# A change to a kernel

A Trainium2 kernel in raw Bass. Each change is traced through the code before it is run; then its result is given, and at the end why.

## The inputs

The reference program's inputs, by name, type and shape:

~~~text
x: float32 [8, 512, 2048]
ctx_4096: float32 [8, 512, 2048]
L0_ffn_W: float32 [2048, 2048]
L0_ffn_bias: float32 [2048]
L0_ffn_A: float32 [16, 16, 2048]
L0_ffn_Bf: float32 [16, 2048, 16]
L0_ffn_coeffs: float32 [16]
L0_ffn_scales: float32 [16]
~~~

## The kernel

This version passes the check below. Parts that the changes do not touch are left out, as marked.

~~~python
from contextlib import ExitStack
import numpy as np
import concourse.bass as bass
from concourse import mybir
F32 = mybir.dt.float32
F16 = mybir.dt.float16
I32 = mybir.dt.int32
ALU = mybir.AluOpType
ACT = mybir.ActivationFunctionType
AX = mybir.AxisListType
T = 128
BATCH, L, D = 8, 512, 2048
TB = L // T
WC = 512
CH = 256
CHUNKS = D // CH
N = BATCH * CHUNKS
SUB = CH // T
XB, VB, LB = 3, 2, 5
LAG, KQ, WR = 14, 4, 3
PW, PREPARED = 4, 8
TOPK = int(2 * np.log(L))
KEPT2 = TOPK - 8
NEG = -3.0e38
EPS = 1e-5
ROWS = BATCH * L
TILES = ROWS // T
OT = D // T
DB = D // T
EXPERTS, RANK = 16, 16
# ... lines 31 to 36 stand in the diff
LINKS, TILE_LINKS = 12, 9
def position_order():
    p = np.arange(T)
    return np.concatenate([p, 2 * T - 1 - p, 2 * T + p, L - 1 - p])
def transform_matrices():
    half = 2 * T
    at, lag = np.arange(T) + 0.5, np.arange(half)
    even, odd = np.arange(0, T, 2), np.arange(1, T, 2)
    cyc = 2 * np.pi * np.concatenate([even, odd]) / half
    neg = 2 * np.pi * (np.arange(T) + 0.5) / half
    nyquist = np.sin(np.pi * at)
# ... lines 48 to 64 stand in the diff
        return
    engine.wait_ge(sem, value)
def wait_apart(nc, engine, sem, value, cell):
    at_least(engine, sem, value)
    nc.vector.memset(cell, 0.0)
def inverse_root(nc, dve, veps, root, sq, out, gain, link, base):
    nc.vector.tensor_scalar(root.bitcast(I32), veps.bitcast(I32), -0.5, float(ROOT_BITS), ALU.mult, ALU.add
                            ).then_inc(link, 1)
    for i in range(3):
        last = i == 2
        at = base + 4 * i
        dve.wait_ge(link, at + 1)
        nc.vector.tensor_tensor(sq, root, root, ALU.mult).then_inc(link, 1)
        dve.wait_ge(link, at + 2)
        nc.vector.tensor_tensor(sq, sq, veps, ALU.mult).then_inc(link, 1)
        dve.wait_ge(link, at + 3)
        factor = gain if last else 1.0
        nc.vector.tensor_scalar(sq, sq, -0.5 * factor, 1.5 * factor, ALU.mult, ALU.add).then_inc(link, 1)
        dve.wait_ge(link, at + 4)
        op = nc.vector.tensor_tensor(out if last else root, root, sq, ALU.mult)
        if last:
            return op
        op.then_inc(link, 1)
def inverse_root_of_tile(nc, dve, veps, root, sq, out, gain, link, base):
    nc.vector.tensor_scalar(root.bitcast(I32), veps.bitcast(I32), -0.5, float(ROOT_BITS), ALU.mult, ALU.add
                            ).then_inc(link, 1)
    for i in range(3):
        last = i == 2
        factor = gain if last else 1.0
        at = base + 3 * i
        dve.wait_ge(link, at + 1)
        nc.vector.tensor_scalar(sq, root, root, veps, ALU.mult, ALU.mult).then_inc(link, 1)
        dve.wait_ge(link, at + 2)
        nc.vector.tensor_scalar(sq, sq, -0.5 * factor, 1.5 * factor, ALU.mult, ALU.add).then_inc(link, 1)
        dve.wait_ge(link, at + 3)
        op = nc.vector.tensor_scalar(out if last else root, sq, root, None, ALU.mult)
        if last:
            return op
        op.then_inc(link, 1)
class Shared:
    def __init__(self, nc, ctx, x, values, consts):
        sb = lambda name, shape, dt=F32: ctx.enter_context(nc.sbuf_tensor(name, shape, dt))
        sem = lambda name: ctx.enter_context(nc.semaphore(name))
# ... lines 108 to 118 stand in the diff
        self.ident_in = sem("ident_in")
        self.const_in = [sem(f"const_in{i}") for i in range(2)]
        self.x_in = [sem(f"x_in{i}") for i in range(XB)]
        self.v_in = [sem(f"v_in{i}") for i in range(VB)]
        self.last_in = [sem(f"last_in{i}") for i in range(LB)]
    def load_x(self, sp, n):
        sp.dma_start(self.xs[n % XB][:, :, :], chunk_of(self.x, n)).then_inc(self.x_in[n % XB], 16)
    def load_v(self, sp, n):
        sp.dma_start(self.vs[n % VB][:, :, :], chunk_of(self.values, n)).then_inc(self.v_in[n % VB], 16)
        sp.dma_start(self.last[n % LB][:, :], last_row_of(self.values, n).partition_broadcast(T)
                     ).then_inc(self.last_in[n % LB], 16)
# ... lines 130 to 136 stand in the diff
def chunk_of(dram, n):
    return dram[n // CHUNKS, :, columns_of(n)].rearrange("(k p) d -> p k d", p=T)
def parts_of(dram, n):
    return dram[n // CHUNKS, :, :, columns_of(n)].rearrange("k p d -> p k d")
def last_row_of(dram, n):
# ... lines 142 to 149 stand in the diff
    with ExitStack() as ctx:
        sb = lambda name, shape, dt=F32: ctx.enter_context(nc.sbuf_tensor(name, shape, dt))
        sem = lambda name: ctx.enter_context(nc.semaphore(name))
# ... lines 153 to 161 left out
        with ExitStack() as early:
            pre = lambda name, shape, dt=F32: early.enter_context(nc.sbuf_tensor(name, shape, dt))
# ... lines 164 to 166 left out
            p_hi = [pre(f"p_hi{i}", [T, D], F16) for i in range(2)]
            p_lo = [pre(f"p_lo{i}", [T, D], F16) for i in range(2)]
            p_hi_t = [pre(f"p_hi_t{i}", [T, DB, T], F16) for i in range(2)]
            p_lo_t = pre("p_lo_t", [T, DB, T], F16)
        b_in_sb = w_sb[:, 2:4, :].rearrange("p a d -> p (a d)").rearrange("p (e i r) -> p e i r", e=EXPERTS, i=OT)
        attn = sb("f_attn", [T, D])
        row_hi = sb("f_rowhi", [T, D], F16)
        row_lo = sb("f_rowlo", [T, D], F16)
        w_hi = [sb(f"f_whi{i}", [T, TB, KQ, T], F16) for i in range(WR)]
        w_lo = [sb(f"f_wlo{i}", [T, TB, KQ, T], F16) for i in range(WR)]
        h_hi = [sb(f"f_hhi{i}", [T, KQ, L], F16) for i in range(4)]
        h_lo = [sb(f"f_hlo{i}", [T, KQ, L], F16) for i in range(4)]
# ... lines 179 to 192 left out
        tq = sb("a_tq", [T, TB, CH])
        tv = sb("a_tv", [T, TB, CH])
        vk = [sb(f"a_vk{i}", [T, 5, CH]) for i in range(2)]
        uk = [sb(f"a_uk{i}", [T, 5, CH]) for i in range(2)]
        prod = sb("a_prod", [T, 4, CH])
        zu = sb("a_zu", [T, 4, CH])
        zv = sb("a_zv", [T, 4, CH])
        zf = sb("a_zf", [T, 4, CH])
        tu = sb("a_tu", [T, 4, CH])
        tw = sb("a_tw", [T, 4, CH])
        tf = sb("a_tf", [T, 4, CH])
# ... lines 204 to 220 stand in the diff
        corr = ps[:, 0:2, :, :].rearrange("p g j c -> p g (j c)")
        mask_set = sem("a_mask_set")
        q_normed = sem("a_q_normed")
# ... lines 224 to 247 left out
        top_b_found = sem("a_top_b_found")
        top_b_cut = sem("a_top_b_cut")
        all_marked = sem("a_all_marked")
# ... lines 251 to 259 stand in the diff
        w0_used = sem("a_w0_used")
        z_paired = sem("a_z_paired")
        z_added = sem("a_z_added")
# ... lines 263 to 265 left out
        last_raised = sem("a_last_raised")
# ... lines 267 to 344 left out
        def finished_group(w):
            at = product_window(w - 1)
            return 4 * at[0] + at[1] // 2 if at and at[1] % 2 else None
        @block.sync
        def _(sp):
            def load_x(n):
                if n < N:
                    at_least(sp, q_mm, 2 * (n - XB + 1))
                    shared.load_x(sp, n)
            def load_v(n):
                if n >= N:
                    return
                at_least(sp, v_mm, 2 * (n - VB + 1))
                at_least(sp, z_added, n - LB + 1)
                shared.load_v(sp, n)
# ... lines 360 to 368 left out
            def load_attn(r, early):
# ... lines 370 to 374 left out
                cols = slice(0, D) if r % TB else slice(0, D - CH) if early else slice(D - CH, D)
                sp.wait_ge(parts_out, 16 * (CHUNKS * (r // TB + 1) - (r % TB == 0 and early)))
                sp.dma_start(attn[:, cols], part_rows[r * T:(r + 1) * T, cols]).then_inc(attn_in, 16)
# ... lines 378 to 383 stand in the diff
            def store_h(r):
                sp.wait_ge(hi_done, r + 1)
                sp.dma_start(hrow[0, r * T:(r + 1) * T, :], row_hi[:, :]).then_inc(h_out, 16)
# ... lines 387 to 396 left out
            def load_weights(u):
# ... lines 398 to 401 left out
                for dst, source in ((w_hi, whi), (w_lo, wlo)):
                    sp.dma_start(dst[u % WR][:, :, :, :].rearrange("p a k o -> p (a k o)"),
                                 source[:, o, q].rearrange("p a k o -> p (a k o)")).then_inc(w_in[u % WR], 16)
            def load_h(b, q):
                if b >= BATCH:
                    return
                unit_read(16 * (b - 1) + 12 + q)
                sp.wait_ge(h_out, 32 * TB * (b + 1))
                cols = slice(q * KQ * T, (q + 1) * KQ * T)
                for dst, part in ((h_hi, 0), (h_lo, 1)):
                    sp.dma_start_transpose(dst[q][:, :, :], hrow[part, b * L:(b + 1) * L, cols]).then_inc(h_in[q], 16)
            def load_group(g):
# ... lines 414 to 422 left out
                sp.dma_start(x1p[:, :, :], x1s[b * L:(b + 1) * L, cols].rearrange("(i p) d -> p i d", p=T)
# ... lines 424 to 456 left out
            def load_first_rows(k, dst):
                sp.dma_start(dst, x_rows[k * T:(k + 1) * T, :]).then_inc(px_in[k], 16)
            shared.load_v(sp, 0)
            shared.load_fold(sp)
            load_first_rows(0, rows[0][:, :])
            load_first_rows(1, rows[1][:, :])
            load_first_rows(2, w_sb[:, 0, :])
# ... lines 464 to 470 stand in the diff
            per = EXPERTS // ER
            for h in range(ER):
                for vec, dst in ((coeffs, mix), (scales, mix2)):
                    part = vec[h * per:(h + 1) * per].unsqueeze(1).broadcast_to([per, RANK])
                    sp.dma_start(dst[:, h:h + 1], part.unsqueeze(2)).then_inc(mix_in, 16)
# ... lines 476 to 483 left out
            for w in range(windows + 1):
                r, g, at = row_tile(w), finished_group(w), product_window(w)
# ... lines 486 to 494 left out
                if at:
# ... lines 496 to 501 left out
                    store_group(g)
                    load_group(g + 1)
                if row_tile(w - 1) is not None:
# ... lines 505 to 510 stand in the diff
                    load_tile(2 * w - 4 + PW)
                    turn_high(2 * w - 3)
                    store_low(2 * w - 4)
# ... lines 514 to 520 left out
                if at:
                    load_weights(unit + 3)
                load_v(w + 3)
                if w == LAG - 1:
# ... lines 525 to 532 stand in the diff
                    load_tile(2 * w - 3 + PW)
                    store_low(2 * w - 3)
                if PREPARED + 1 <= w < PREPARED + 1 + TB:
                    for n in range(TB * (w - PREPARED - 1), TB * (w - PREPARED)):
                        sp.dma_start(wscale[n * T:(n + 1) * T].unsqueeze(1), down[:, n:n + 1]).then_inc(scale_out, 16)
                if 1 <= w <= N:
# ... lines 539 to 541 left out
                if at and at[1] == 7:
                    load_h(at[0] + 1, 3)
            sp.wait_ge(out_out, 16 * 4 * BATCH)
        @block.tensor
        def _(pe):
            def fold_matmul(pair, j, k, source):
                return nc.tensor.matmul(ps[:, pair, j, :], fold[:, k, :], source, start=True, stop=True)
# ... lines 549 to 563 left out
            def queries(n):
# ... lines 565 to 569 left out
                    pe.wait_ge(out_moved, n - 1)
                fold_matmul(2, 0, 0, q[:, 0, :])
                fold_matmul(2, 1, 2, q[:, 3, :]).then_inc(q_mm, 1)
                if n < 2:
# ... lines 574 to 602 stand in the diff
                    pe.wait_ge(q_used, 2 * (n + 2))
                else:
                    pe.wait_ge(out_moved, n)
                lags(2, 0, w0_mm)
            def correlate(n):
                pe.wait_ge(prod_added, 2 * (n + 1))
                at_least(pe, w1_used, 2 * n)
                for g in range(SUB):
                    for cls in range(2):
                        for k in range(2):
                            mm = nc.tensor.matmul(corr[:, g, cls * 2 * T:(cls + 1) * 2 * T],
                                                  prod[:, 2 * k + cls, g * T:(g + 1) * T],
                                                  inv[:, cls, k, :], start=(k == 0), stop=(k == 1))
                    mm.then_inc(corr_mm, 1)
            def output(n):
                if n + 2 < N:
# ... lines 619 to 623 left out
                for j, z in enumerate((zu, zf)):
                    for i, (k0, s0, k1, s1) in enumerate(((0, 0, 3, 3), (2, 1, 1, 2))):
                        nc.tensor.matmul(ps[:, 2 + j, i, :], outm[:, k0, :], z[:, s0, :], start=True, stop=False)
                        mm = nc.tensor.matmul(ps[:, 2 + j, i, :], outm[:, k1, :], z[:, s1, :], start=False, stop=True)
                    mm.then_inc(out_mm, 1)
            def product(at, i):
                if at is None:
                    return
                b, part = at
                o, k = part // 2, 8 * (part % 2) + i
# ... lines 634 to 639 left out
                for t in range(TB):
# ... lines 641 to 647 left out
                    mm = nc.tensor.matmul(f_ps[:, t, :], h_lo[q][:, kq, rows_t], w_hi[u % WR][:, :, kq, :],
                                          start=False, stop=(k == DB - 1))
                    if k == DB - 1:
                        mm.then_inc(product_mm, 1)
                if kq == KQ - 1 and k < DB - 1:
                    mm.then_inc(w_read, 1)
            def turn_b(h):
                at_least(pe, b_weighted, h)
                turned_b = f_ps[:, :, :].rearrange("p a (i o) -> p (a i) o", o=T)
                for i in range(OT):
# ... lines 658 to 664 stand in the diff
                for h in range(ER):
                    mm = nc.tensor.matmul(f_ps[:, j, :], bt_sb[:, h, n * T:(n + 1) * T],
                                          a_sb[:, h, j * WC:(j + 1) * WC], start=(h == 0), stop=(h == ER - 1))
                mm.then_inc(delta_mm, 1)
            def fill(w, at, i):
                if i < 3 and 1 <= w <= PREPARED:
                    delta(2 * w - 2, i + 1)
                if 3 <= i < 7 and 1 <= w <= PREPARED:
                    delta(2 * w - 1, i - 3)
                if i == 7 and w < PREPARED:
                    delta(2 * w, 0)
                product(at, i)
            pe.wait_ge(shared.const_in[0], 16)
# ... lines 678 to 711 stand in the diff
                    queries(w + 1)
                if w == 0:
                    pe.wait_ge(b_weighted, ER)
                    pe.wait_ge(a_in, 16)
                    fill(w, at, 7)
        @block.scalar
        def _(act):
            def copy(out, source, **how):
                return nc.scalar.activation(out, source, ACT.Copy, **how)
            def normalise(n):
                if n >= N:
                    return
                act.wait_ge(shared.x_in[n % XB], 16 * (n // XB + 1))
                at_least(act, stat_done, TB * (n // CHUNKS))
                gain = stat[:, n // CHUNKS % 2]
                for k in range(TB):
                    op = nc.scalar.activation(xs[n % XB][:, k, :], xs[n % XB][:, k, :], ACT.Identity,
                                              bias=gain[:, 1, k:k + 1], scale=gain[:, 0, k:k + 1])
                op.then_inc(q_normed, 1)
            def double_last(n):
                if n >= N:
                    return
                act.wait_ge(shared.last_in[n % LB], 16 * (n // LB + 1))
# ... lines 735 to 741 stand in the diff
                    return
                k = m % (2 * TB)
                row = rows[w % 2]
                act.wait_ge(rows_in[w % 2], 16 * rows_job(w))
                copy(row[:, :], row[:, :], accum_out=row_sums[:, k:k + 1]).then_inc(rows_summed, 1)
                act.wait_ge(rows_summed, m + 1)
                copy(minus_mean[:, k:k + 1], row_sums[:, k:k + 1], scale=-1.0 / D).then_inc(mean_known, 1)
# ... lines 749 to 751 left out
            def move_spectrum(n, dst, mm, moved, patched):
                act.wait_ge(mm, 2 * n + 1)
                copy(dst[:, 1:3, :], ps[:, 2, :, :])
                copy(dst[:, 0, :], ps[:, 2, 0, :]).then_inc(moved, 1)
                act.wait_ge(mm, 2 * n + 2)
                copy(dst[:, 3, :], ps[:, 3, 0, :], scale=rows_but_0[:, 0:1])
                copy(dst[:, 4, :], ps[:, 3, 1, :])
                act.wait_ge(moved, n + 1)
                copy(dst[0:1, 1, :], ps[0:1, 3, 0, :]).then_inc(patched, 1)
            def move_values(n):
                at_least(act, w0_used, 2 * (n - 1))
# ... lines 763 to 773 stand in the diff
                    act.wait_ge(corr_mm, SUB * n + g + 1)
# ... lines 775 to 788 stand in the diff
                act.wait_ge(corr_folded, min(n + 2, N))
                copy(skew[:, :, :], ps[:, 2:4, 1, :]).then_inc(out_copied, 1)
            def row_normalise(w, r):
                act.wait_ge(f_shift_done, r + 1)
                act.wait_ge(x1_out, 16 * (r + 1))
                nc.scalar.activation(rows[w % 2][:, :], rows[w % 2][:, :], ACT.Identity, bias=f_shift[:, 0:1],
                                     scale=f_gain[:, 0:1]).then_inc(h_done, 1)
            def row_high(w, r):
                act.wait_ge(h_done, r + 1)
                at_least(act, h_out, 32 * r)
                copy(row_hi[:, :], rows[w % 2][:, :]).then_inc(hi_done, 1)
# ... lines 800 to 806 left out
            def tile_scaled(n):
                q = n % PW
                act.wait_ge(pw_scale_known, n + 1)
                copy(w_sb[:, q, :], w_sb[:, q, :], scale=up[n % 2][:, 0:1]).then_inc(pw_scaled, 1)
            def tile_high(n):
# ... lines 812 to 814 left out
                copy(p_hi[n % 2][:, :], w_sb[:, n % PW, :]).then_inc(p_hi_done, 1)
# ... lines 816 to 824 left out
            for k, packed in enumerate(b_sb):
                h, i = k // 2, k % 2 * 8
                copy(packed.rearrange("p a (i e r) -> p (a i) e r", e=EXPERTS // ER, r=RANK),
                     b_in_sb[:, h * EXPERTS // ER:(h + 1) * EXPERTS // ER, i:i + 8, :].rearrange("p e i r -> p i e r")
# ... lines 829 to 836 stand in the diff
                    tile_scaled(2 * w - 3)
                    tile_high(2 * w - 3)
                if w < N:
# ... lines 840 to 842 left out
                if w < N:
                    exponents(w)
                if w + 1 < N:
                    move_values(w + 1)
                double_last(w + 2)
                if w + 1 < N:
                    move_upper(w + 1)
                if 0 < w <= PREPARED:
                    tile_scaled(2 * w - 2)
                if w < N:
                    scale(w)
                if 1 <= w <= N:
                    copy_output(w - 1)
                if r is not None:
                    row_normalise(w, r)
                    row_high(w, r)
                if 0 < w <= PREPARED:
# ... lines 860 to 862 left out
        def _(pool):
            def pairs(t):
                return t.rearrange("p (a j) c -> p j a c", j=2)
            def add(whole, part, op):
                return nc.gpsimd.tensor_tensor(whole, whole, part, op)
            def fold_values(n):
                if n >= N:
                    return
                v = vs[n % VB]
                pool.wait_ge(shared.v_in[n % VB], 16 * (n // VB + 1))
                at_least(pool, u_mm, 2 * n)
                by_half = pairs(v[:, :, :])
                nc.gpsimd.tensor_tensor(tv[:, 0:2, :], by_half[:, 0], by_half[:, 1], ALU.add).then_inc(v_paired, 1)
                pool.wait_ge(v_paired, n + 1)
                pool.wait_ge(doubled, n + 1)
                add(tv[:, 0:2, :], twice[:, :].unsqueeze(1).broadcast_to([T, 2, CH]), ALU.subtract
                    ).then_inc(v_lowered, 1)
                pool.wait_ge(v_lowered, n + 1)
                nc.gpsimd.tensor_tensor(tv[:, 2:4, :], by_half[:, 0], by_half[:, 1], ALU.subtract
# ... lines 882 to 884 left out
                nc.gpsimd.tensor_tensor(v[:, 0:2, :], by_half[:, 0], by_half[:, 1], ALU.add)
                nc.gpsimd.tensor_tensor(v[:, 2:4, :], by_half[:, 0], by_half[:, 1], ALU.subtract
                                        ).then_inc(v_folded, 1)
            def fold_queries(n):
                if n >= N:
# ... lines 890 to 893 left out
                nc.gpsimd.tensor_tensor(tq[:, 0:2, :], q[:, 0:2, :], q[:, 2:4, :], ALU.add)
                nc.gpsimd.tensor_tensor(tq[:, 2:4, :], q[:, 0:2, :], q[:, 2:4, :], ALU.subtract
# ... lines 896 to 898 left out
                nc.gpsimd.tensor_tensor(q[:, 0:2, :], by_half[:, 0], by_half[:, 1], ALU.add)
                nc.gpsimd.tensor_tensor(q[:, 2:4, :], by_half[:, 0], by_half[:, 1], ALU.subtract
                                        ).then_inc(q_folded, 1)
            def add_products(n):
                pool.wait_ge(q_used, 2 * (n + 1))
                add(prod[:, 0:2, :], term[:, 0:2, :], ALU.add).then_inc(prod_added, 1)
                add(prod[:, 2:4, :], term[:, 2:4, :], ALU.subtract).then_inc(prod_added, 1)
            def add_upper(n):
                pool.wait_ge(w1_used, 2 * (n + 1))
                add(zu[:, 0:2, :], tu[:, 0:2, :], ALU.add).then_inc(zu_added, 1)
                add(zu[:, 2:4, :], tu[:, 2:4, :], ALU.subtract)
                pool.wait_ge(zu_added, n + 1)
                pool.wait_ge(last_raised, n + 1)
                add(zu[0:1, 0, :], last[n % LB][0:1, :], ALU.add).then_inc(zu_raised, 1)
            def add_lower(n):
                pool.wait_ge(w0_used, 2 * (n + 1))
                add(zv[:, 0:2, :], tw[:, 0:2, :], ALU.add)
                add(zv[:, 2:4, :], tw[:, 2:4, :], ALU.subtract).then_inc(z_paired, 1)
                add(zf[:, 0:2, :], tf[:, 0:2, :], ALU.add).then_inc(zf_added, 1)
                add(zf[:, 2:4, :], tf[:, 2:4, :], ALU.subtract)
                pool.wait_ge(zf_added, n + 1)
                add(zf[0:1, 0, :], last[n % LB][0:1, :], ALU.add)
                pool.wait_ge(z_paired, n + 1)
                pool.wait_ge(zu_raised, n + 1)
                add(zu[:, 0:2, :], zv[:, 0:2, :], ALU.add)
                add(zu[:, 2:4, :], zv[:, 2:4, :], ALU.add).then_inc(z_added, 1)
            def add_row(w, r):
                pool.wait_ge(rows_in[w % 2], 16 * rows_job(w))
                pool.wait_ge(attn_in, 16 * (r + r // TB + 2))
                add(rows[w % 2][:, :], attn[:, :], ALU.add).then_inc(row_added, 1)
            def add_bias(g):
                pool.wait_ge(x1p_in, 16 * (g + 1))
                pool.wait_ge(bias_in, 16 * (g + 1))
                add(x1p[:, :, :], bias_sb[:, :].unsqueeze(1).broadcast_to([T, TB, WC]), ALU.add
                    ).then_inc(bias_added, 1)
            def add_group(g):
                pool.wait_ge(bias_added, g + 1)
                for t in range(TB):
                    pool.wait_ge(y_done, TB * g + t + 1)
                    add(x1p[:, t, :], y[:, t, :], ALU.add).then_inc(y_added, 1)
# ... lines 939 to 941 left out
            def tile_low(n):
                pool.wait_ge(p_hi_done, n + 1)
                at_least(pool, p_lo_turned, 16 * (n - 1))
                nc.gpsimd.tensor_tensor(p_lo[n % 2][:, :], w_sb[:, n % PW, :], p_hi[n % 2][:, :], ALU.subtract
# ... lines 946 to 951 left out
            for w in range(windows + 1):
                r, g, at = row_tile(w), finished_group(w), product_window(w)
                if 0 < w < N:
# ... lines 955 to 957 left out
                if 1 <= w <= N:
# ... lines 959 to 961 left out
                if 1 <= w <= N:
# ... lines 963 to 969 left out
                if at and at[1] % 2 == 0:
                    add_bias(4 * at[0] + at[1] // 2)
        @block.vector
        def _(dve):
            def product(out, a, b):
                return nc.vector.tensor_tensor(out, a, b, ALU.mult)
            def multiply_queries(n):
                v = vk[n % 2]
                dve.wait_ge(v_patched, n + 1)
                at_least(dve, corr_mm, SUB * n)
                at_least(dve, z_added, n - 1)
                dve.wait_ge(q_mm, 2 * n + 1)
                product(prod[:, 0:2, :], ps[:, 2, :, :], v[:, 0:3:2, :])
                product(term[:, 2:4, :], ps[:, 2, :, :], v[:, 3:5, :]).then_inc(q_used, 1)
# ... lines 984 to 995 stand in the diff
                dve.wait_ge(w1_mm, 2 * n + 1)
                dve.wait_ge(u_patched, n + 1)
                product(zu[:, 0:2, :], ps[:, 0, :, :], u[:, 0:3:2, :])
                product(zu[:, 2:4, :], ps[:, 0, :, :], u[:, 3:5, :]).then_inc(w1_used, 1)
                dve.wait_ge(w1_mm, 2 * n + 2)
                product(tu[:, 0:2, :], ps[:, 1, :, :], u[:, 3:5, :])
                product(tu[:, 2:4, :], ps[:, 1, :, :], u[:, 1:3, :]).then_inc(w1_used, 1)
            def multiply_lower(n):
                u, v = uk[n % 2], vk[n % 2]
                at_least(dve, z_added, n)
                dve.wait_ge(w0_mm, 2 * n + 1)
                product(zv[:, 0:2, :], ps[:, 2, :, :], v[:, 0:3:2, :])
                product(zv[:, 2:4, :], ps[:, 2, :, :], v[:, 3:5, :])
                product(zf[:, 0:2, :], ps[:, 2, :, :], u[:, 0:3:2, :])
                product(zf[:, 2:4, :], ps[:, 2, :, :], u[:, 3:5, :]).then_inc(w0_used, 1)
                dve.wait_ge(w0_mm, 2 * n + 2)
                dve.wait_ge(prod_added, 2 * min(n + 2, N))
                product(tw[:, 0:2, :], ps[:, 3, :, :], v[:, 3:5, :])
                product(tw[:, 2:4, :], ps[:, 3, :, :], v[:, 1:3, :])
                product(tf[:, 0:2, :], ps[:, 3, :, :], u[:, 3:5, :])
                product(tf[:, 2:4, :], ps[:, 3, :, :], u[:, 1:3, :]).then_inc(w0_used, 1)
            def part_corr(n):
                dve.wait_ge(odd_moved, SUB * (n + 1))
                even, odd = corr[:, :, 0:2 * T], corr[:, :, 2 * T:4 * T]
                nc.vector.tensor_tensor(odd, even, side[:, :, :], ALU.subtract)
                nc.vector.tensor_tensor(even, even, side[:, :, :], ALU.add).then_inc(corr_folded, 1)
            def largest(n):
                wait_apart(nc, dve, corr_folded, n + 1, idle[:, 0:1])
                for g in range(SUB):
                    op = nc.vector.max(top_a[:, g, :], corr[:, g, :])
                op.then_inc(top_a_found, 1)
                dve.wait_ge(top_a_found, n + 1)
                for g in range(SUB):
                    op = nc.vector.tensor_scalar(minus_max[:, g:g + 1], top_a[:, g, 0:1], -1.0, None, ALU.mult)
                op.then_inc(max_negated, 1)
            def choose(n):
                for g in range(SUB):
                    wait_apart(nc, dve, exp_done, SUB * n + g + 1, idle[:, 1 + g:2 + g])
                    nc.vector.match_replace(corr[:, g, :], top_a[:, g, :], corr[:, g, :], NEG).then_inc(first_marked, 1)
                for g in range(SUB):
                    wait_apart(nc, dve, first_marked, SUB * n + g + 1, idle[:, 3 + g:4 + g])
                    nc.vector.max(top_b[:, g, :], corr[:, g, :]).then_inc(top_b_found, 1)
                dve.wait_ge(top_b_found, SUB * (n + 1))
                nc.vector.memset(top_b[:, :, KEPT2:8], NEG).then_inc(top_b_cut, 1)
                wait_apart(nc, dve, top_b_cut, n + 1, idle[:, 5:6])
                for g in range(SUB):
# ... lines 1042 to 1053 stand in the diff
                    return
                gain, column = stat[:, (m // TB + 1) % 2, :, m % TB:m % TB + 1], slice(m % (2 * TB), m % (2 * TB) + 1)
                dve.wait_ge(rows_done, m + 1)
                at_least(dve, stat_done, m)
                nc.vector.tensor_scalar(s_veps[:, :], squares[:, column], 1.0 / D, EPS, ALU.mult, ALU.add
# ... lines 1059 to 1063 left out
                nc.vector.tensor_scalar(gain[:, 1, :], minus_mean[:, column], gain[:, 0, :], None, ALU.mult
                                        ).then_inc(stat_done, 1)
            def part_output(n):
                dve.wait_ge(out_copied, n + 1)
                at_least(dve, parts_out, 16 * n)
                by_sign = so[:, :, :].rearrange("p (j s) c -> p s j c", s=2)
                even, odd = ps[:, 2:4, 0, :], skew[:, :, :]
                nc.vector.tensor_tensor(by_sign[:, 0], even, odd, ALU.add)
                nc.vector.tensor_tensor(by_sign[:, 1], even, odd, ALU.subtract).then_inc(out_moved, 1)
            def row_statistics(w, r):
# ... lines 1074 to 1080 left out
                nc.vector.tensor_scalar(f_veps[:, :], f_mv[:, 1:2], EPS, None, ALU.add).then_inc(f_var_done, 1)
            def row_gain(r):
# ... lines 1083 to 1086 left out
                nc.vector.tensor_scalar(f_shift[:, :], f_mv[:, 0:1], f_gain[:, 0:1], -1.0, ALU.mult, ALU.mult
                                        ).then_inc(f_shift_done, 1)
            def row_low(w, r):
                dve.wait_ge(hi_done, r + 1)
                at_least(dve, h_out, 32 * r)
                nc.vector.tensor_tensor(row_lo[:, :], rows[w % 2][:, :], row_hi[:, :], ALU.subtract).then_inc(lo_done, 1)
# ... lines 1093 to 1103 left out
            def first_gain():
# ... lines 1105 to 1109 left out
                nc.vector.tensor_scalar(veps[:, :], x_mv[:, :, 1], EPS, None, ALU.add).then_inc(x_var_done, 1)
                dve.wait_ge(x_var_done, 1)
                inverse_root(nc, dve, veps[:, :], root[:, :], sq[:, :], stat[:, 0, 0, :], 1.0, x_link, 0
                             ).then_inc(x_link, 1)
                dve.wait_ge(x_link, LINKS + 1)
                nc.vector.scalar_tensor_tensor(out=stat[:, 0, 1, :], in0=x_mv[:, :, 0], scalar=-1.0,
                                               in1=stat[:, 0, 0, :], op0=ALU.mult, op1=ALU.mult).then_inc(x_link, 1)
            def weigh(h):
                dve.wait_ge(b_turned, h + 1)
                by_row = bt_sb[:, h, :].rearrange("e (p i) -> e i p", i=OT)
                nc.vector.tensor_scalar(by_row, f_ps[:, :, :].rearrange("p a (i o) -> p (a i) o", o=T), mix[:, h:h + 1],
                                        None, ALU.mult).then_inc(b_weighted, 1)
            def tile_add(n, j):
# ... lines 1123 to 1125 left out
                part = w_sb[:, n % PW, j * WC:(j + 1) * WC]
                nc.vector.tensor_tensor(part, part, f_ps[:, j, :], ALU.add).then_inc(pw_added, 1)
            def tile_scale(n):
# ... lines 1129 to 1135 left out
                nc.vector.tensor_scalar(inverse2[:, :].bitcast(I32), floor2[:, :].bitcast(I32), -1.0,
                                        float(INV_BITS), ALU.mult, ALU.add).then_inc(pw_link, 1)
                dve.wait_ge(pw_link, 3 * n + 3)
                at_least(dve, pw_scaled, n - 1)
                nc.vector.tensor_scalar(down[:, n:n + 1], floor2[:, :], 1.0 / (W_SCALE * H_SCALE), None, ALU.mult)
                nc.vector.tensor_scalar(up[n % 2][:, :], inverse2[:, :], W_SCALE, None, ALU.mult
                                        ).then_inc(pw_scale_known, 1)
            for k, source in enumerate((rows[0][:, :], rows[1][:, :], w_sb[:, 0, :], w_sb[:, 1, :])):
                first_statistics(k, source)
            first_gain()
            for w in range(windows + 1):
                r, g = row_tile(w), finished_group(w)
                if g is not None:
                    scale_group(g)
# ... lines 1150 to 1156 stand in the diff
                close_statistics(w)
                if row_tile(w - 1) is not None:
                    row_low(w - 1, row_tile(w - 1))
                if 1 <= w <= N:
# ... lines 1161 to 1164 left out
                if w == 0:
                    dve.wait_ge(mix_in, 32 * ER)
                    nc.vector.tensor_tensor(mix[:, :], mix[:, :], mix2[:, :], ALU.mult).then_inc(mixed, 1)
                    dve.wait_ge(mixed, 1)
                    weigh(0)
                if w < N:
# ... lines 1171 to 1176 stand in the diff
                    tile_scale(2 * w - 2)
                    for j in range(TB - 1):
                        tile_add(2 * w - 1, j)
# ... lines 1180 to 1182 left out
                if 1 <= w <= N:
# ... lines 1184 to 1186 left out
def program(nc, x, values, W, bias, A, Bf, coeffs, scales, consts, out):
    parts = nc.dram_tensor("parts_scratch", [BATCH, 4, T, D], F32, kind="Internal").ap()
    x1s = nc.dram_tensor("x1_scratch", [ROWS, D], F32, kind="Internal").ap()
    hrow = nc.dram_tensor("h_scratch", [2, ROWS, D], F16, kind="Internal").ap()
    whi = nc.dram_tensor("whi_scratch", [T, D // WC, DB // KQ, TB, KQ, T], F16, kind="Internal").ap()
    wlo = nc.dram_tensor("wlo_scratch", [T, D // WC, DB // KQ, TB, KQ, T], F16, kind="Internal").ap()
    wscale = nc.dram_tensor("wscale_scratch", [D], F32, kind="Internal").ap()
    with ExitStack() as ctx:
        shared = Shared(nc, ctx, x, values, consts)
        flow(nc, shared, x, W, A, Bf, coeffs, scales, parts, x1s, hrow, bias, whi, wlo, wscale, out)
_INS = ["x", "ctx_4096", "L0_ffn_W", "L0_ffn_bias", "L0_ffn_A", "L0_ffn_Bf", "L0_ffn_coeffs", "L0_ffn_scales"]
def kernel(**inputs):
# ... lines 1199 to 1201 left out
    arrays, args, consts = {}, [], {}
    for name in _INS:
        a = np.asarray(inputs[name])
        if name in ("x", "ctx_4096"):
            a = a[:, position_order()]
        a = np.ascontiguousarray(a)
# ... lines 1208 to 1216 stand in the diff
    return r.results[0]["out_0_dram"][:, np.argsort(position_order())]
~~~

## The check

Each version is built for the chip and then run in the instruction-level simulator with its race detector on. The run must end, and the outputs must be finite and agree with the reference within bounds. A version can fail by a data race, a semaphore race, a deadlock, NaN or inf, wrong values, a read of memory that it has not written, or a refusal by the build. The simulator fills memory that was never written with NaN and refuses most reads of bytes that still belong to an earlier tile.

## Change 1, to the kernel above

~~~diff
--- before.py
+++ after.py
@@ -31,6 +31,7 @@
 ER = EXPERTS * RANK // T
 W_SCALE = 2.0 ** 14
 H_SCALE = 2.0 ** 10
+LAG_SCALE = 2.0 ** 12
 EXP_BITS = 0x7F800000
 INV_BITS = 0x7F000000
 ROOT_BITS = 0x5F3759DF
@@ -48,17 +49,19 @@
     fold = np.stack([np.cos(np.outer(at, cyc)), np.sin(np.outer(at, cyc)),
                      np.cos(np.outer(at, neg)), np.sin(np.outer(at, neg))])
     fold[1][:, 0] = nyquist
-    lag_cyc = np.stack([np.cos(np.outer(lag[:T], cyc)), np.sin(np.outer(lag[:T], cyc))])
-    lag_cyc[1][:, 0] = -np.cos(np.pi * lag[:T])
-    lag_neg = np.stack([np.cos(np.outer(lag, neg)), np.sin(np.outer(lag, neg))]).reshape(2, 2, T, T)
+    lags = np.stack([np.cos(np.outer(lag, cyc)), np.sin(np.outer(lag, cyc)),
+                     np.cos(np.outer(lag, neg)), np.sin(np.outer(lag, neg))])
+    lags[1][:, 0] = -np.cos(np.pi * lag)
+    lags = lags.reshape(4, 2, T, T).transpose(2, 1, 0, 3)
+    high = lags.astype(np.float16)
+    low = (lags - high).astype(np.float16)
     inv = 2 * np.stack([[np.cos(np.outer(w, lag)), np.sin(np.outer(w, lag))] for w in (cyc, neg)]) / L
     inv[0, 0, 0] /= 2
     inv[0, 1, 0] = np.cos(np.pi * lag) / L
-    out = np.stack([m.T / half for m in fold])
+    out = np.stack([m.T / (half * LAG_SCALE) for m in fold])
     out[0][0] /= 2
     out[1][0] /= 2
-    return {"fold": fold.transpose(1, 0, 2), "lag_cyc": lag_cyc.transpose(1, 0, 2),
-            "lag_neg": lag_neg.transpose(2, 0, 1, 3), "inv": inv.transpose(2, 0, 1, 3),
+    return {"fold": fold.transpose(1, 0, 2), "lags": np.stack([high, low], axis=1), "inv": inv.transpose(2, 0, 1, 3),
             "out": out.transpose(1, 0, 2), "ident": np.eye(T)}
 def at_least(engine, sem, value):
     if isinstance(value, int) and value <= 0:
@@ -108,11 +111,9 @@
         self.x, self.values, self.consts = x, values, consts
         self.stat = sb("stat", [T, 2, 2, TB])
         self.fold = sb("fold", [T, 4, T])
-        self.lag_cyc = sb("lag_cyc", [T, 2, T])
-        self.lag_neg = sb("lag_neg", [T, 2, 2, T])
+        self.lags = sb("lags", [T, 2, 2, 4, T], F16)
         self.inv = sb("inv", [T, 2, 2, 2 * T])
         self.outm = sb("outm", [T, 4, T])
-        self.ident = sb("ident", [T, T])
         self.xs = [sb(f"xs{i}", [T, TB, CH]) for i in range(XB)]
         self.vs = [sb(f"vs{i}", [T, TB, CH]) for i in range(VB)]
         self.last = [sb(f"last{i}", [T, CH]) for i in range(LB)]
@@ -130,7 +131,7 @@
     def load_fold(self, sp):
         sp.dma_start(self.fold[:], self.consts["fold"]).then_inc(self.const_in[0], 16)
     def load_matrices(self, sp):
-        for name, dst in (("inv", self.inv), ("lag_cyc", self.lag_cyc), ("lag_neg", self.lag_neg), ("out", self.outm)):
+        for name, dst in (("inv", self.inv), ("lags", self.lags), ("out", self.outm)):
             sp.dma_start(dst[:], self.consts[name]).then_inc(self.const_in[1], 16)
 def columns_of(n):
     return slice((n % CHUNKS) * CH, (n % CHUNKS + 1) * CH)
@@ -142,8 +143,7 @@
     return dram[n // CHUNKS, 3 * T, columns_of(n)]
 def flow(nc, shared, x, W, A, Bf, coeffs, scales, parts, x1s, hrow, bias, whi, wlo, wscale, out):
     x_rows = x.rearrange("b l d -> (b l) d")
-    stat, fold, lag_cyc, lag_neg, inv, outm, ident = (
-        shared.stat, shared.fold, shared.lag_cyc, shared.lag_neg, shared.inv, shared.outm, shared.ident)
+    stat, fold, lag_mat, inv, outm = shared.stat, shared.fold, shared.lags, shared.inv, shared.outm
     xs, vs, last = shared.xs, shared.vs, shared.last
     part_rows = parts.rearrange("b k p d -> (b k p) d")
     windows = CHUNKS * (BATCH - 1) + LAG + CHUNKS
@@ -204,17 +204,18 @@
         term = tf
         wts = sb("a_wts", [T, SUB, L])
         side = sb("a_side", [T, SUB, 2 * T])
-        wt = sb("a_wt", [T, TB, CH])
-        w_even = sb("a_w_even", [T, 2, CH])
-        w_odd = sb("a_w_odd", [T, 2, CH])
+        w_row = sb("a_w_row", [T, 2, SUB, L], F16)
+        w_lag = sb("a_w_lag", [T, 2, SUB * TB, T], F16)
         b_sb = [zu[:, :, :], zv[:, :, :], zf[:, :, :], tu[:, :, :]]
         so = sb("a_so", [T, TB, CH])
+        ident = so[:, 0, 0:T]
         twice = sb("a_twice", [T, CH])
         skew = side
         top_a = sb("a_top_a", [T, SUB, 8])
         top_b = sb("a_top_b", [T, SUB, 8])
         minus_max = sb("a_minus_max", [T, SUB])
         total = sb("a_total", [T, SUB])
+        total_down = sb("a_total_down", [T, SUB])
         share = sb("a_share", [T, SUB])
         ps = ctx.enter_context(nc.psum_tensor("a_ps", [T, 4, 2, CH], F32))
         f_ps = ctx.enter_context(nc.psum_tensor("f_ps", [T, TB, WC], F32))
@@ -251,9 +252,9 @@
         kept = sem("a_kept")
         share_known = sem("a_share_known")
         scaled = sem("a_scaled")
-        turned = sem("a_turned")
-        wt_moved = sem("a_wt_moved")
-        w_folded = sem("a_w_folded")
+        total_scaled = sem("a_total_scaled")
+        w_low = sem("a_w_low")
+        w_turned = sem("a_w_turned")
         w1_mm = sem("a_w1_mm")
         w1_used = sem("a_w1_used")
         w0_mm = sem("a_w0_mm")
@@ -378,6 +379,12 @@
             def store_parts(n):
                 sp.wait_ge(out_moved, n + 1)
                 sp.dma_start(parts_of(parts, n), so[:, :, :]).then_inc(parts_out, 16)
+            def turn_weights(n):
+                at_least(sp, w0_mm, 2 * n)
+                for part, written in enumerate((scaled, w_low)):
+                    sp.wait_ge(written, SUB * (n + 1))
+                    sp.dma_start_transpose(w_lag[:, part, :, :], w_row[:, part, :, :].rearrange("p g l -> p (g l)")
+                                           ).then_inc(w_turned, 16)
             def store_x1(w, r):
                 sp.wait_ge(row_added, r + 1)
                 sp.dma_start(x1s[r * T:(r + 1) * T, :], rows[w % 2][:, :]).then_inc(x1_out, 16)
@@ -464,7 +471,7 @@
             load_first_rows(3, w_sb[:, 1, :])
             shared.load_x(sp, 0)
             shared.load_matrices(sp)
-            sp.dma_start(ident[:, :], shared.consts["ident"]).then_inc(shared.ident_in, 16)
+            sp.dma_start(ident, shared.consts["ident"]).then_inc(shared.ident_in, 16)
             shared.load_v(sp, 1)
             shared.load_x(sp, 1)
             sp.dma_start(b_in_sb, Bf.rearrange("e (p i) r -> p e (i r)", i=OT)).then_inc(b_in, 16)
@@ -505,6 +512,9 @@
                     store_h(row_tile(w - 1))
                 if w > PREPARED:
                     load_rows(w + 1)
+                if at and at[1] == 7:
+                    for q in range(2):
+                        load_h(at[0] + 1, q)
                 if made:
                     store_high(2 * w - 4)
                     turn_low(2 * w - 4)
@@ -525,8 +535,9 @@
                     for q in range(4):
                         load_h(0, q)
                 if at and at[1] == 7:
-                    for q in range(3):
-                        load_h(at[0] + 1, q)
+                    load_h(at[0] + 1, 2)
+                if w < N:
+                    turn_weights(w)
                 if made:
                     store_high(2 * w - 3)
                     turn_low(2 * w - 3)
@@ -574,29 +585,18 @@
                     pe.wait_ge(u_patched, n + 1)
                 fold_matmul(3, 0, 1, q[:, 2, :])
                 fold_matmul(3, 1, 3, q[:, 1, :]).then_inc(q_mm, 1)
-            def turn(n):
-                for g in range(SUB):
-                    pe.wait_ge(scaled, SUB * n + g + 1)
-                    if g == 0:
-                        pe.wait_ge(kept, SUB * (n + 1))
-                    for k in range(TB):
-                        mm = nc.tensor.transpose(ps[:, k // 2, k % 2, g * T:(g + 1) * T],
-                                                 wts[:, g, k * T:(k + 1) * T], ident[:, :])
-                mm.then_inc(turned, 1)
             def lags(pair, h, mm_done):
                 for k in range(2):
-                    half = T // 2
-                    nc.tensor.matmul(ps[0:half, pair + k, 0, :], lag_cyc[:, k, 0:half], w_even[:, h, :],
-                                     start=True, stop=True)
-                    nc.tensor.matmul(ps[half:T, pair + k, 0, :], lag_cyc[:, k, half:T], w_odd[:, h, :],
-                                     start=True, stop=True)
-                    for j in range(2):
-                        mm = nc.tensor.matmul(ps[:, pair + k, 1, :], lag_neg[:, k, j, :], wt[:, 2 * h + j, :],
-                                              start=(j == 0), stop=(j == 1))
+                    for cls in range(2):
+                        for j in range(2):
+                            for constant, part in ((0, 0), (0, 1), (1, 0)):
+                                mm = nc.tensor.matmul(ps[:, pair + k, cls, :], lag_mat[:, constant, j, 2 * cls + k, :],
+                                                      w_lag[:, part, 2 * h + j::TB, :],
+                                                      start=(j == 0 and constant + part == 0),
+                                                      stop=(j == 1 and constant == 1))
                     mm.then_inc(mm_done, 1)
             def upper_lags(n):
-                pe.wait_ge(w_folded, n + 1)
-                pe.wait_ge(wt_moved, 2 * (n + 1))
+                pe.wait_ge(w_turned, 32 * (n + 1))
                 lags(0, 1, w1_mm)
             def lower_lags(n):
                 if n + 1 < N:
@@ -658,7 +658,7 @@
                     if i % 8 == 0:
                         pe.wait_ge(b_packed, 2 * h + i // 8 + 1)
                     packed = b_sb[2 * h + i // 8].rearrange("p a (i o) -> p (a i) o", o=T)
-                    mm = nc.tensor.transpose(turned_b[:, i, :], packed[:, i % 8, :], ident[:, :])
+                    mm = nc.tensor.transpose(turned_b[:, i, :], packed[:, i % 8, :], ident)
                 mm.then_inc(b_turned, 1)
             def delta(n, j):
                 at_least(pe, pw_added, TB * (n - 1) + j + 1)
@@ -678,34 +678,31 @@
             values(0)
             upper(0)
             queries(0)
-            pe.wait_ge(shared.const_in[1], 16 * 4)
+            pe.wait_ge(shared.const_in[1], 16 * 3)
             pe.wait_ge(shared.ident_in, 16)
             turn_b(0)
             for w in range(windows):
                 at = product_window(w)
-                if 1 <= w <= N:
-                    turn(w - 1)
                 fill(w, at, 0)
+                fill(w, at, 1)
                 if 1 <= w <= N:
                     upper_lags(w - 1)
-                fill(w, at, 1)
-                if 1 <= w <= N:
                     lower_lags(w - 1)
                 fill(w, at, 2)
                 if w < N:
                     correlate(w)
                 fill(w, at, 3)
+                fill(w, at, 4)
                 if w + 1 < N:
                     values(w + 1)
                 if w == 0:
                     turn_b(1)
-                fill(w, at, 4)
+                fill(w, at, 5)
                 if w + 1 < N:
                     upper(w + 1)
-                fill(w, at, 5)
+                fill(w, at, 6)
                 if 1 <= w <= N:
                     output(w - 1)
-                fill(w, at, 6)
                 if w > 0:
                     fill(w, at, 7)
                 if w + 1 < N:
@@ -735,7 +732,7 @@
                 at_least(act, v_lowered, n)
                 copy(twice[:, :], last[n % LB][:, :], scale=2.0).then_inc(doubled, 1)
                 act.wait_ge(doubled, n + 1)
-                copy(last[n % LB][0:1, :], last[n % LB][0:1, :], scale=float(L)).then_inc(last_raised, 1)
+                copy(last[n % LB][0:1, :], last[n % LB][0:1, :], scale=L * LAG_SCALE).then_inc(last_raised, 1)
             def statistics(w):
                 m = stats_tile(w)
                 if m is None:
@@ -763,11 +760,6 @@
                 move_spectrum(n, vk[n % 2], v_mm, v_moved, v_patched)
             def move_upper(n):
                 move_spectrum(n, uk[n % 2], u_mm, u_moved, u_patched)
-            def move_lags(n):
-                act.wait_ge(turned, n + 1)
-                at_least(act, w0_mm, 2 * n)
-                for h in range(2):
-                    copy(wt[:, 2 * h:2 * h + 2, :], ps[:, h, :, :]).then_inc(wt_moved, 1)
             def part_corr(n):
                 at_least(act, out_moved, n - 1)
                 for g in range(SUB):
@@ -775,14 +767,15 @@
                     copy(side[:, g, :], corr[:, g, 2 * T:4 * T]).then_inc(odd_moved, 1)
             def exponents(n):
                 act.wait_ge(max_negated, n + 1)
-                at_least(act, turned, n)
+                at_least(act, kept, SUB * n)
                 for g in range(SUB):
                     nc.scalar.activation(wts[:, g, :], corr[:, g, :], ACT.Exp, bias=minus_max[:, g:g + 1]
                                          ).then_inc(exp_done, 1)
             def scale(n):
+                at_least(act, w_turned, 32 * n)
                 for g in range(SUB):
                     act.wait_ge(share_known, SUB * n + g + 1)
-                    copy(wts[:, g, :], wts[:, g, :], scale=share[:, g:g + 1]).then_inc(scaled, 1)
+                    copy(w_row[:, 0, g, :], corr[:, g, :], scale=share[:, g:g + 1]).then_inc(scaled, 1)
             def copy_output(n):
                 act.wait_ge(out_mm, 2 * (n + 1))
                 at_least(act, out_moved, n)
@@ -829,8 +822,6 @@
                      ).then_inc(b_packed, 1)
             for w in range(windows):
                 r = row_tile(w)
-                if 1 <= w <= N:
-                    move_lags(w - 1)
                 normalise(w + 2)
                 statistics(w)
                 if 1 < w <= PREPARED + 1:
@@ -984,12 +975,6 @@
                 dve.wait_ge(q_mm, 2 * n + 2)
                 product(prod[:, 2:4, :], ps[:, 3, :, :], v[:, 1:3, :])
                 product(term[:, 0:2, :], ps[:, 3, :, :], v[:, 3:5, :]).then_inc(q_used, 1)
-            def fold_lags(n):
-                dve.wait_ge(wt_moved, 2 * (n + 1))
-                at_least(dve, w0_mm, 2 * n)
-                high = wt[:, :, :].rearrange("p (h j) c -> p j h c", j=2)[:, 1]
-                nc.vector.tensor_tensor(w_even[:, :, :], ps[:, 0:2, 0, :], high, ALU.add)
-                nc.vector.tensor_tensor(w_odd[:, :, :], ps[:, 0:2, 0, :], high, ALU.subtract).then_inc(w_folded, 1)
             def multiply_upper(n):
                 u = uk[n % 2]
                 at_least(dve, out_mm, 2 * n)
@@ -1042,12 +1027,22 @@
                     nc.vector.match_replace(corr[:, g, :], top_b[:, g, :], corr[:, g, :], NEG).then_inc(all_marked, 1)
                 for g in range(SUB):
                     dve.wait_ge(all_marked, SUB * n + g + 1)
-                    nc.vector.scalar_tensor_tensor(out=wts[:, g, :], in0=corr[:, g, :], scalar=NEG, in1=wts[:, g, :],
+                    nc.vector.scalar_tensor_tensor(out=corr[:, g, :], in0=corr[:, g, :], scalar=NEG, in1=wts[:, g, :],
                                                    op0=ALU.is_le, op1=ALU.mult, accum_out=total[:, g:g + 1]
                                                    ).then_inc(kept, 1)
                 for g in range(SUB):
                     dve.wait_ge(kept, SUB * n + g + 1)
-                    nc.vector.reciprocal(share[:, g:g + 1], total[:, g:g + 1]).then_inc(share_known, 1)
+                    nc.vector.tensor_scalar(total_down[:, g:g + 1], total[:, g:g + 1], 1.0 / LAG_SCALE, None, ALU.mult
+                                            ).then_inc(total_scaled, 1)
+                for g in range(SUB):
+                    dve.wait_ge(total_scaled, SUB * n + g + 1)
+                    nc.vector.reciprocal(share[:, g:g + 1], total_down[:, g:g + 1]).then_inc(share_known, 1)
+            def weights_low(n):
+                for g in range(SUB):
+                    dve.wait_ge(scaled, SUB * n + g + 1)
+                    nc.vector.scalar_tensor_tensor(out=w_row[:, 1, g, :], in0=corr[:, g, :], scalar=share[:, g:g + 1],
+                                                   in1=w_row[:, 0, g, :], op0=ALU.mult, op1=ALU.subtract
+                                                   ).then_inc(w_low, 1)
             def close_statistics(w):
                 m = stats_tile(w - 1)
                 if m is None:
@@ -1150,7 +1145,6 @@
                 if w < N:
                     multiply_queries(w)
                 if 1 <= w <= N:
-                    fold_lags(w - 1)
                     multiply_upper(w - 1)
                 if 1 < w <= PREPARED + 1:
                     tile_scale(2 * w - 3)
@@ -1171,6 +1165,7 @@
                     part_corr(w)
                     largest(w)
                     choose(w)
+                    weights_low(w)
                 if w == 0:
                     weigh(1)
                 if 0 < w <= PREPARED:
@@ -1208,9 +1203,9 @@
         arrays[f"in_{name}_dram"] = a
         args.append(nc.dram_tensor(f"in_{name}_dram", a.shape, mybir.dt.from_np(a.dtype), kind="ExternalInput").ap())
     for name, a in transform_matrices().items():
-        a = np.ascontiguousarray(a.astype(np.float32))
+        a = np.ascontiguousarray(a if a.dtype == np.float16 else a.astype(np.float32))
         arrays[f"const_{name}_dram"] = a
-        consts[name] = nc.dram_tensor(f"const_{name}_dram", a.shape, F32, kind="ExternalInput").ap()
+        consts[name] = nc.dram_tensor(f"const_{name}_dram", a.shape, mybir.dt.from_np(a.dtype), kind="ExternalInput").ap()
     out = nc.dram_tensor("out_0_dram", (BATCH, L, D), F32, kind="ExternalOutput").ap()
     program(nc, *args, consts, out)
     r = _run(nc, [arrays], core_ids=[0])
~~~

### Trace

1. The hunks, in the diff's order.
 - Constants: `LAG_SCALE` = 4096. `lag_cyc`/`lag_neg` become one fp16 `lags` of shape [128,2,2,4,128], and `out` is divided by 4096.
 - `Shared`: `self.lags` replaces two tensors and `self.ident` is dropped. `load_matrices` issues three DMAs.
 - `flow`: `wt`, `w_even`, `w_odd` go. fp16 `w_row` [128,2,2,512], `w_lag` [128,2,8,128] and `total_down` come. `ident` becomes `so[:, 0, 0:T]`.
 - Semaphores: `turned`, `wt_moved`, `w_folded` are replaced by `total_scaled`, `w_low`, `w_turned`.
 - SP: `turn_weights(w)` is new, and the `load_h` calls for q = 0, 1 move earlier.
 - PE: `turn` is removed, `lags` uses fp16 with three terms, and the `fill` order shifts.
 - ACT: `move_lags` is removed, `exponents` waits on `kept`, `scale` reads `corr` and writes `w_row`, and the last row is raised by L*4096.
 - DVE: `fold_lags` is removed, the masked weights go into `corr`, and `total_scaled` and `weights_low(w)` are added.
 - Host: constants keep fp16.

2. Constants and shapes. `lags` (4,256,128) is reshaped to (4,2,128,128) and transposed to [lag, j, m, freq]; stacking on axis 1 gives [128,2,2,4,128], the tile's shape. Index `2 * cls + k` picks cos/sin of `cyc` for cls 0 and of `neg` for cls 1. The old even/odd folding is replaced by the full 256 lags of `cyc`, which is the same sum. `const_in[1]` reaches 3 × 16 = 48, and PE waits for `16 * 3`. These agree.

3. Scale. `total_down` = total/4096, so `share` = 4096/total and the weights carry 4096. The last row is raised by L*4096, and `outm` divides by 256*4096. The factor cancels in both terms.

4. Transposed layout. `turn_weights` turns a 2-byte [128,1024] source into [128,8,128], so block a = 4g + k holds lags of k against the channels of g. `2 * h + j::TB` takes blocks 2h+j and 2h+j+4, giving 2 × 128 = 256 columns, the width of `ps[:, pair + k, cls, :]`. All printed transposes use the SP queue, so the warning in the Trainium skill's "DMA: Bandwidth & Descriptors" about two transposing streams does not bite here.

5. Accumulation. Each ps pair is one bank (2*256*4 = 2048 bytes). Per (k, cls), six matmuls run: start only at j=0, (0,0), and stop at j=1, (1,0). The cls 1 start comes after the cls 0 group has ended. The Trainium skill's "PSUM — Partial Sum Buffer" says a start clears bits and not data, so cls 0's sums stay.

6. Does `ident` in `so` get overwritten early? `turn_b(0)` and `turn_b(1)` read it before and during w=0. The first `so` write is `part_output(0)`, behind `out_copied` 1, behind `out_mm` 2, issued by PE after `turn_b(1)`. The matmul completion order on PE closes this.

7. `corr` banks. `scalar_tensor_tensor(out=corr, in0=corr, in1=wts)` has one PSUM input. ACT's `scale` for g=0 waits `share_known`; both `kept` waits precede that on DVE. `weights_low` for g=0 waits `scaled` 2n+1 and reads bank 0 while ACT may be reading bank 1. PE next writes banks 0, 1 behind `w_turned` 32(n+1), which follows both `scaled` and `w_low`. No overlap appears.

8. `w_turned` counts. Two DMAs of 16 per n; the next pair is issued only after `w0_mm` 2n, and lower_lags(n-1) follows the wait on 32n. The waits take whole multiples of 32, so mixing is excluded.

9. `weights_low` placement: can its wait be met where it stands? On DVE, window w runs `part_corr(w)`, `largest(w)`, `choose(w)`, `weights_low(w)`, then `if 0 < w <= PREPARED:` `tile_scale(2 * w - 2)`. Formerly DVE had no wait on `scaled` there. The new one is `dve.wait_ge(scaled, SUB * n + g + 1)`. On ACT, window w runs `exponents`, `move_values(w + 1)`, `double_last`, `move_upper(w + 1)`, then `if 0 < w <= PREPARED: tile_scaled(2 * w - 2)`, then `scale(w)`.

10. By hand, w=0. `0 < w` is false, so ACT skips `tile_scaled` and runs `scale(0)`, after `share_known` 1 and 2. `scaled` reaches 2. DVE's `weights_low(0)` needs 1 and 2 and passes, and `w_low` reaches 2. `turn_weights(0)` on SP can then go.

11. w=1. `choose(1)` on DVE raises `share_known` to 4. `weights_low(1)`, g=0, waits `scaled` >= 3. On ACT, `tile_scaled(0)` comes first: `act.wait_ge(pw_scale_known, n + 1)` with n=0, so >= 1. The printed increment of `pw_scale_known` ends `tile_scale(n)`. Its calls are `tile_scale(2 * w - 3)` under `1 < w`, not yet reached at w=1, and `tile_scale(2 * w - 2)` after `weights_low(w)`. `pw_scale_known` is therefore 0 when ACT waits for 1.

12. Is there an escape? ACT cannot pass to `scale(1)`, because its own stream blocks at the wait. DVE cannot reach `tile_scale(0)`, because `weights_low(1)` waits for `scaled` 3, raised only by `scale(1)`. Each waits for an instruction behind the other's wait. Lines 1129 to 1135 lie inside `tile_scale` itself, so they cannot run earlier either. No schedule changes this, since each engine keeps program order at its waits.

13. A middle trip, w=5, has the same form (n = 8 awaits 9, with `tile_scale(8)` behind `weights_low(5)`). At w=9 and beyond `tile_scaled(2 * w - 2)` is skipped and the cycle vanishes, but w=1 comes first.

14. Space: removed 4096+2048+2048+512+1024+2048 = 11776 bytes per partition; added 3 × 4096 = 12288 plus a few for `total_down`. Growth is about half a KiB; the total cannot be formed from the printed lines.

15. Weighing: the layout, scaling, accumulation and bank order hold. The cycle of step 12 is certain and is met in window 1, before any output is complete. The forecast is a hang between ACT and DVE.

Verdict before the run: it deadlocks (chance of passing: 3 in 100).

### Result

The version deadlocked.

~~~text
DeadlockException: Deadlock detected!
simulate(): machine quiescent with 25 timeline(s) still parked — deadlock:
  core 0 I-103: parked on SemWait { wait: SyncWait { sync_type: semaphore, id: 144, ant_name: Some("a_scaled"), wait_mode: sem_ge_imm, wait_value: Some(4), wait_reg: None }, receive_overhead_ns: 0 }
  core 0 I-14903: parked on SemWait { wait: SyncWait { sync_type: semaphore, id: 189, ant_name: Some("p_w_scale_known"), wait_mode: sem_ge_imm, wait_value: Some(1), wait_reg: None }, receive_overhead_ns: 8 }
  core 0 I-18341: parked on SemWait { wait: SyncWait { sync_type: semaphore, id: 118, ant_name: Some("a_q_used"), wait_mode: sem_ge_imm, wait_value: Some(6), wait_reg: None }, receive_overhead_ns: 35 }
  core 0 I-21394: parked on SemWait { wait: SyncWait { sync_type: semaphore, id: 144, ant_name: Some("a_scaled"), wait_mode: sem_ge_imm, wait_value: Some(3), wait_reg: None }, receive_overhead_ns: 7 }
[cut]
~~~

## Trying a fix

Steps 11 and 12 found it: I-21394 is DVE in `weights_low(1)` awaiting `a_scaled` 3; I-14903 is ACT in `tile_scaled(0)` awaiting `p_w_scale_known` 1. The repair must run `scale(w)` before `tile_scaled(2 * w - 2)`, since `choose(w)` already supplies its share. The message is cut.

~~~diff
--- before.py
+++ after.py
@@ -839,8 +839,8 @@
                 if w + 1 < N:
                     move_upper(w + 1)
+                if w < N:
+                    scale(w)
                 if 0 < w <= PREPARED:
                     tile_scaled(2 * w - 2)
-                if w < N:
-                    scale(w)
                 if 1 <= w <= N:
                     copy_output(w - 1)
~~~

`scale(w)` now waits only for `choose(w)` and the previous turn; `weights_low(w)` then passes, DVE reaches `tile_scale(2 * w - 2)`, and ACT meets its wait. No count or allocation changes. The remaining risk is a hidden fault in later windows: the earlier `load_h` for q = 0, 1 waits for `h_out`, and a store supplying that count may stand in a left-out line behind it. A pass is still more likely. Chance of passing: 74 in 100.

The patched version passed the check.

The pass confirms that the swap breaks the cycle and that no second fault stops the simulator; the patched version was not run on a chip. The patch cures the fault. It gives up only the old ACT order: `tile_scaled(2 * w - 2)` now follows `scale(w)`. Moving `weights_low(w)` behind `tile_scale(2 * w - 2)` on DVE is another place to mend, not run, so the "must" in the plan of the repair was too strong: the swap on ACT is one way to break the cycle. The forecast's left-out store behind the earlier `load_h` was a guess; no deadlock came of it.

## Why change 1 failed

The rule that decides the case is that each engine executes its own stream in order at its waits; it comes from the code and the message. Before the change ACT had the same order, but no DVE wait on `scaled` stood ahead of `tile_scale(2 * w - 2)`, so DVE always reached it. A chip would hang too (not run): the Trainium skill's "Debugging Trainium Hangs" lists unsatisfiable semaphore waits as a cause of hangs.

The trace in hindsight. The forecast of a deadlock was right. Step 11 decided it, with step 12 closing the escapes; both hold. Step 12 treats the left-out part of `tile_scale` as unable to run earlier, which the message bears out. Step 7 on the banks and step 14 on space rested partly on left-out lines. The patched version, which differs from the failing one only in the ACT order, passed with the new layout, scaling, bank order and space in place; no run tested any of these hunks alone.

To carry over. When a change adds a wait to one engine's loop for another engine's result, compare the order of both loops in each window where a conditional call starts or stops, and check that nothing ahead of the awaited increment waits, directly or through another engine, for something behind the new wait.
